# A change to a kernel

A Trainium2 kernel in raw Bass. Each change is traced through the code before it is run; then its result is given, and at the end why.

## The kernel

This version passes the check below. Parts that the changes do not touch are left out, as marked.

~~~python
from contextlib import ExitStack
import concourse.bass as bass
from concourse import mybir
F32 = mybir.dt.float32
F32R = mybir.dt.float32r
I32 = mybir.dt.int32
ALU = mybir.AluOpType
ACT = mybir.ActivationFunctionType
AX = mybir.AxisListType
P = 128
HEADS, HD = 16, 64
SCALE = 8.0
# ... lines 13 to 16 left out
class Chain:
    def __init__(self, eng, sem):
        self.eng, self.sem, self.n = eng, sem, 0
    def put(self, instruction):
        self.n += 1
        instruction.then_inc(self.sem, 1)
    def do(self, instruction):
        self.put(instruction)
        self.eng.wait_ge(self.sem, self.n)
def flamingo_block(nc, x, ctx_in, g_xattn, g_ffn, Wq, Wkv, Wo, null_kv, q_scale, k_scale,
                   ln_in_g, ln_in_b, ln_ctx_g, ln_ctx_b, ln_out_g, ln_out_b,
                   WmT, WpT, Wc1T, Wc2T, WqT, out):
    B, N, D = x.shape
    J = ctx_in.shape[1]
    KEYS = J + 1
    PACK = HEADS * KEYS
    KT = (PACK + P - 1) // P
    PAIRS = HEADS // 2
    INNER = HEADS * HD
    TILES = B * N // P
    TPB = TILES // B
    CT = 4
    CW = CT * P
    CH = TILES // CT
    CPB = CH // B
    DK = D // P
    FULL = WmT.shape[1]
    ITER = FULL // 3
    FT = ITER // P
# ... lines 46 to 52 stand in the diff
    NEW_MAX = R * ITER * B
    xt = x.rearrange("b (c k p) d -> p (b c k) d", p=P, k=CT)
    ot = out.rearrange("b (c k p) d -> (b c) p k d", p=P, k=CT)
    wm_v = WmT.rearrange("(k p) f -> p k f", p=P)
    wp_v = WpT.rearrange("(j p) c -> p j c", p=P)
    es = ExitStack()
    with es:
        def sem(name):
            return es.enter_context(nc.semaphore(name))
# ... lines 62 to 64 left out
        def place(name, shape, dt, offset=None):
            nbytes = 4
            for s in shape[1:]:
                nbytes *= s
            nbytes = (nbytes + 31) // 32 * 32
            if offset is None:
                offset = top[0]
                top[0] += nbytes
                assert top[0] <= END, (name, top[0], END)
            assert offset + nbytes <= END, name
            return nc.alloc_sbuf_tensor_at(name, shape, dt, offset=offset)
        es.enter_context(nc.sbuf_tensor("fence", [P, (END - LO) // 4 - 8], F32))
        SMALL = 1176
        ident = place("ident", [P, P], F32)
# ... lines 79 to 82 left out
        G = place("G", [P, D], F32)
        TB = place("TB", [P, D], F32)
# ... lines 85 to 88 left out
        rows = place("rows", [7, D], F32, o_rows)
        resid = place("resid", [P, TILES, D], F32)
        o_xn = top[0]
        XN = DK * QW * 4
        xnh, xnl = [], []
        for c in range(QC):
            xnh.append(place(f"xnh{c}", [P, DK, QW], F32R))
            xnl.append(place(f"xnl{c}", [P, DK, QW], F32R))
        o_xn1 = o_xn + QC * XN
        o_a = top[0]
# ... lines 99 to 104 stand in the diff
        VW = [place(f"VW{b}", [P, KT, 2, D], F32R, o_vw + 2 * VWB * b) for b in range(B)]
        VWh, VWl = ([VW[b][:, :, a, :] for b in range(B)] for a in range(2))
        top[0] += 2 * VWB * B
        o_wq = top[0]
        Wqh = place("Wqh", [P, DK, INNER], F32R)
        Wql = place("Wql", [P, DK, INNER], F32R)
        o_end = top[0]
        o_sq = top[0]
        sq_a = place("sq_a", [P, INNER], F32)
        z = place("z", [P, CT, D], F32)
        xf = place("xf", [P, DK, QW], F32)
        o_e = top[0]
        E = place("E", [P, 2, KT * P], F32)
        ph = place("ph", [P, KT, P], F32R)
        pl = place("pl", [P, KT, P], F32R)
        ob = place("ob", [P, 2, D], F32)
        u = place("u", [P, 2, D], F32)
        o_raw = top[0]
        wm_raw = place("wm_raw", [P, DK, ITER], F32)
        wp_raw = place("wp_raw", [P, FT, D], F32)
        o_top = top[0]
# ... lines 126 to 142 stand in the diff
        Wph = place("Wph", [P, FT, D], F32R, o_wq)
        Wpl = place("Wpl", [P, FT, D], F32R, o_wq + FT * D * 4)
        HW = FT * CW * 4
        hh_a = place("hh_a", [P, FT, CW], F32R, o_vw)
        hl_a = place("hl_a", [P, FT, CW], F32R, o_a)
        hh_b = place("hh_b", [P, FT, CW], F32R, o_a + 2 * AB)
        hl_b = place("hl_b", [P, FT, CW], F32R, o_vw + 2 * VWB)
        assert HW <= 2 * AB and HW + DK * CW * 4 <= 2 * VWB
        hh = [hh_a, hh_a, hh_b, hh_a]
        hl = [hl_a, hl_a, hl_b, hl_a]
        xch_a = place("xch_a", [P, DK, CW], F32R, o_vw + HW)
        xcl_a = place("xcl_a", [P, DK, CW], F32R, o_sq)
        xch_b = place("xch_b", [P, DK, CW], F32R, o_xn1)
        xcl_b = place("xcl_b", [P, DK, CW], F32R, o_xn1 + DK * CW * 4)
        xch = [xch_a, xch_a, xch_a, xch_b]
        xcl = [xcl_a, xcl_a, xcl_a, xcl_b]
        yo = place("yo", [P, 2, CT, D], F32, o_raw)
        w_c2 = place("w_c2", [P, FULL], F32, o_e)
        w_split = place("w_split", [P, FULL], F32R, o_e + FULL * 4)
        over = place("over", [P, FULL], F32, o_e + FULL * 4)
        assert 2 * HID == P and 2 * FULL * 4 <= o_raw - o_e
        ck = place("ck", [P, FULL], F32, o_xn1)
        assert FULL * 4 <= QC * XN
        ps = es.enter_context(nc.psum_tensor("ps", [P, 8, 512], F32))
# ... lines 167 to 190 left out
        nv = par[:, 6:7]
        qk = cols("qk", 1)
# ... lines 193 to 250 left out
        x_in = [sem(f"x_in{g}") for g in range(len(XG))]
        gate_in, wq_in, wk_in, wv_in, wo_in, wqT_in, ctx_dma, par_in, nullk_in, wm_in, wc_in = map(
            sem, ("gate_in", "wq_in", "wk_in", "wv_in", "wo_in", "wqT_in", "ctx_dma", "par_in", "nullk_in", "wm_in",
                  "wc_in"))
        y_out = [sem(f"y_out{c}") for c in range(CH)]
        y_last = sem("y_last")
        consts = sem("consts")
        zeroed = sem("zeroed")
        pool_chain, dve_chain, act_chain = sem("pool_chain"), sem("dve_chain"), sem("act_chain")
        tanh_done, g_done = sem("tanh_done"), sem("g_done")
        wq_hi, wq_lo = sem("wq_hi"), sem("wq_lo")
        nbc_ready = sem("nbc_ready")
        lv_ready, lr_guess = sem("lv_ready"), sem("lr_guess")
        nbx_ready, z_ready, z_more, pe_xT, xn_full, xn_hi, xn_lo = map(
            sem, ("nbx_ready", "z_ready", "z_more", "pe_xT", "xn_full", "xn_hi", "xn_lo"))
        pe_q, squared, ss_ready, rq_max, rq_guess, rq_ready = map(
            sem, ("pe_q", "squared", "ss_ready", "rq_max", "rq_guess", "rq_ready"))
        pe_scores, scaled, exped, den_ready, normed = map(
            sem, ("pe_scores", "scaled", "exped", "den_ready", "normed"))
        pe_pT, p_hi, p_lo = sem("pe_pT"), sem("p_hi"), sem("p_lo")
        pe_vw, o_copied, o_added, u_ready, x1_ready = map(sem, ("pe_vw", "o_copied", "o_added", "u_ready", "x1_ready"))
        var_ready, rs_guess, rs_ready = sem("var_ready"), sem("rs_guess"), sem("rs_ready")
        out_in = sem("out_in")
        gb_in, qk_ready, kss_ready, kr_guess = map(sem, ("gb_in", "qk_ready", "kss_ready", "kr_guess"))
        gb_ready = sem("gb_ready")
        filled, pe_par, z_first = sem("filled"), sem("pe_par"), sem("z_first")
        wm_hi, wm_lo, wp_hi, wp_lo = map(sem, ("wm_hi", "wm_lo", "wp_hi", "wp_lo"))
        zf_ready, pe_cT, xc_hi, xc_lo = map(sem, ("zf_ready", "pe_cT", "xc_hi", "xc_lo"))
        pe_h, h_hi, h_lo, pe_y, y_ready = map(sem, ("pe_h", "h_hi", "h_lo", "pe_y", "y_ready"))
        y_scaled, y_added = sem("y_scaled"), sem("y_added")
        cz_ready, pe_czT, cT_ready, pe_k, k_copied, k_squared, khat_ready = map(
            sem, ("cz_ready", "pe_czT", "cT_ready", "pe_k", "k_copied", "k_squared", "khat_ready"))
# ... lines 283 to 288 stand in the diff
            sem, ("g_w", "g_h", "g_relu", "g_y", "g_add", "g_small", "g_pe", "g_copy", "g_iota", "g_out", "g_sum",
                  "g_z", "g_turn"))
        G_PE = 1 + 2 * B + 1
        G_SMALL = 2 + B + 3
        held = sem("held")
        g_out2 = [sem(f"g_out{c}") for c in range(CH)]
        SG = [(0, 6), (6, 5), (11, 5)]
# ... lines 296 to 305 stand in the diff
        KBK = ((5, 6), (2, 3))
        XB = (4, 7, 0, 1, 6, 1, 1, 1)
        TURN = {1: 5, 3: 6, 5: 7}
        NORMS = {1: 1, 6: 2, 9: 3}
        def norms(t):
# ... lines 311 to 320 stand in the diff
                dve.wait_ge(y_out[c], 16)
            dve.wait_ge(y_last, 16)
            done, more, nov, nn = (gs[:, n:n + 1] for n in range(4))
# ... lines 324 to 332 left out
            for t in range(TILES):
# ... lines 334 to 336 left out
                dve.tensor_copy(gx[:, :, P * t:P * t + P], ps[:, t % 2, 0:D].rearrange("p (k n) -> p k n", k=DK)).then_inc(g_z, 1)
# ... lines 338 to 345 left out
            with dve.Fori(0, 3) as s:
                at = [2]
                def do(ins):
                    at[0] += 1
                    ins.then_inc(g_sum, 1)
                    dve.wait_ge(g_sum, s * K + at[0])
                do(dve.memset(gn[:, :, :], 0.0))
                dve.memset(gs[:, 30:31], 0.0)
                with dve.Fori(0, FTF) as j:
                    n0 = CH * (s * FTF + j)
                    for c in range(CH):
# ... lines 357 to 359 left out
                        src = ps[:, 4 + 2 * (c % 2):6 + 2 * (c % 2), :]
                        dve.tensor_tensor(dst, dst, src, ALU.add).then_inc(g_add, 1)
# ... lines 362 to 411 left out
        def _(sp):
# ... lines 413 to 417 left out
            sp.dma_start(Wkv_s[:, :, 0:INNER], wkv_v[:, :, 0:INNER]).then_inc(wk_in, 16)
# ... lines 419 to 422 left out
            for a, src in twice:
                sp.dma_start(rows[a:a + 1, 0:P].rearrange("o (s n) -> o s n", s=2),
                             src.unsqueeze(1).to_broadcast([1, 2, HD])).then_inc(par_in, 16)
            sp.dma_start(Wkv_s[:, :, INNER:], wkv_v[:, :, INNER:]).then_inc(wv_in, 16)
            x_load(1)
            sp.dma_start(wqT[:, :, :], WqT.rearrange("(i p) n -> p i n", p=P)).then_inc(wqT_in, 16)
            sp.dma_start(Wo_s[:, :, :], Wo.rearrange("(i p) n -> p i n", p=P)).then_inc(wo_in, 16)
# ... lines 430 to 439 left out
            sp.wait_ge(pe_vwp, len(VWJ))
# ... lines 441 to 473 left out
        def _(pool):
            do = Chain(pool, pool_chain).do
            do(pool.memset(ident[:, :], 0.0))
            pool.affine_select(out=ident[:, :], in_=ident[:, :], compare_op=ALU.not_equal, fill=1.0,
                               base=0, pattern=[[-1, P]], channel_multiplier=1).then_inc(consts, 1)
            with nc.allow_non_contiguous_dma(reason="the null key for every head"):
                for b in range(B):
# ... lines 481 to 490 stand in the diff
                pool.tensor_tensor(xnl[c][:, :, :], xf[:, :, :], xnh[c][:, :, :].bitcast(F32),
                                   ALU.subtract).then_inc(xn_lo, 1)
            def normalise(t):
                pool.wait_ge(den_ready, t + 1)
                pool.tensor_tensor(
                    E[:, t % 2, 0:PACK].rearrange("p (h j) -> p h j", h=HEADS),
                    E[:, t % 2, 0:PACK].rearrange("p (h j) -> p h j", h=HEADS),
                    rden[:, t % 2, :].unsqueeze(2).to_broadcast([P, HEADS, KEYS]),
# ... lines 499 to 507 left out
            def quarters(n):
                return [slice(n // 4 * i, n // 4 * i + n // 4) for i in range(4)]
            def wm_low(h):
                pool.wait_ge(wm_hi, h + 1)
                pool.wait_ge(pe_scores, 3 * (6 + 2 * h))
                for w in quarters(ITER):
                    pool.tensor_tensor(Wml[:, h, w], wm_raw[:, h, w], Wmh[:, h, w].bitcast(F32),
                                       ALU.subtract).then_inc(wm_lo, 1)
            def wp_low(h):
                pool.wait_ge(wp_hi, h + 1)
# ... lines 518 to 526 stand in the diff
                do(pool.memset(ones_b[HD * s:HD * s + HD, HD * s:HD * s + HD], 1.0))
            pool.iota(part_i[:, :], pattern=[[0, 1]], base=0, channel_multiplier=1).then_inc(g_iota, 1)
            xn_low(2)
            xn_low(3)
            pool.wait_ge(pe_vwp, len(VWJ))
            pool.memset(E[:, :, PACK:], 0.0).then_inc(zeroed, 1)
# ... lines 533 to 559 left out
            for w in thirds:
                pool.tensor_tensor(w_split[HID:, w], w_c2[HID:, w], w_split[HID:, w].bitcast(F32),
                                   ALU.subtract).then_inc(wc_cut, 1)
# ... lines 563 to 577 left out
        def _(act):
            for a, src in enumerate((ln_in_g, ln_in_b, ln_ctx_g, ln_ctx_b)):
                act.dma_start(rows[a:a + 1, :], src.rearrange("(o n) -> o n", o=1)).then_inc(gb_in, 16)
# ... lines 581 to 586 left out
            def root_guess(n, y, v, tt):
# ... lines 588 to 591 left out
                act.activation(y, tt, ACT.Exp, scale=-0.5).then_inc(lr_guess, 1)
# ... lines 593 to 598 left out
            def first_z(g, k0=0, k1=CT):
                act.wait_ge(nbx_ready, g + 1)
                if g:
                    act.wait_ge(pe_xT, 2)
                for t in range(CT * g + k0, CT * g + k1):
                    act.activation(z[:, t % CT, :], resid[:, t, :], ACT.Identity, scale=rs_x[:, t:t + 1],
                                   bias=nb_x[:, t:t + 1]).then_inc(z_first, 1)
            def context():
                act.wait_ge(nbc_ready, 1)
                act.activation(cz[:, 0, :], cx[:, 0, :], ACT.Identity, scale=rs_all[0:J, 0:1],
                               bias=nb_all[0:J, 0:1]).then_inc(cz_ready, 1)
            def context_turned():
                act.wait_ge(gb_ready, 1)
                act.wait_ge(pe_czT, 1)
                act.activation(cT[:, 0, :], ps[:, 5, 0:B * J], ACT.Identity,
                               scale=cx_gb[:, 0, 0:1], bias=cx_gb[:, 1, 0:1]).then_inc(cT_ready, 1)
            def wq_high(k):
                act.wait_ge(wq_in, 16)
                act.activation(Wqh[:, k, :], wq_raw[:, k, :], ACT.Copy).then_inc(wq_hi, 1)
            def keys(b, halves=(0, 1)):
                for n in halves:
                    act.wait_ge(pe_k, 2 * b + n + 1)
                    act.activation(kn[0:J, b, 512 * n:512 * n + 512], ps[0:J, KBK[b][n], :],
                                   ACT.Copy).then_inc(k_copied, 1)
            def squared_keys(b):
                act.wait_ge(k_copied, 2 * b + 2)
                act.wait_ge(nullk_in, 16 * B)
                act.activation(ksq[:, b, :], kn[:, b, :], ACT.Square).then_inc(k_squared, 1)
            def key_norms():
                act.wait_ge(kss_ready, 1)
                chain[0] += 1
                act.activation(krt, kss, ACT.Ln).then_inc(act_chain, 1)
                act.wait_ge(act_chain, chain[0])
# ... lines 632 to 659 stand in the diff
                act.activation(VWh[b][:, m:m + 2, :], ps[:, VW_BANK[n], :].rearrange("p (r c) -> p r c", r=2),
                               ACT.Copy).then_inc(vw_hi, 1)
            def xn_high(c):
                act.wait_ge(xn_full, DK * c + DK)
                act.activation(xnh[c][:, :, :], xf[:, :, :], ACT.Copy).then_inc(xn_hi, 1)
            def squares(i):
                act.wait_ge(pe_q, i + 1)
                if i > 1:
                    act.wait_ge(ss_ready, i - 1)
                b0 = QP[i][0]
                act.activation(sq[i % 2][:, :], ps[:, b0:b0 + 2, :].rearrange("p b n -> p (b n)"),
                               ACT.Square).then_inc(squared, 1)
            def query_norms(r):
# ... lines 673 to 677 left out
                act.activation(rq[:, HEADS * t0:HEADS * t1], rqt[:, 0:HEADS * (t1 - t0)], ACT.Exp,
                               scale=-0.5).then_inc(rq_guess, 1)
            def row_norms(t):
# ... lines 681 to 685 left out
                act.activation(rs_n[:, t, n0:n1], rt_n[:, par, n0:n1], ACT.Exp, scale=-0.5).then_inc(rs_guess, 1)
            def exps(t):
                act.wait_ge(scaled, 3 * t + 3)
                act.activation(E[:, t % 2, 0:PACK], E[:, t % 2, 0:PACK], ACT.Exp).then_inc(exped, 1)
            def attention_out(s):
# ... lines 691 to 693 left out
                act.activation(ob[:, s % 2, :], ps[:, BV, D:2 * D], ACT.Copy).then_inc(o_copied, 1)
# ... lines 695 to 704 left out
            def norm_x(c):
                act.wait_ge(nbx_ready, 2)
# ... lines 707 to 710 left out
            def probs_high(s, g):
# ... lines 712 to 716 left out
                act.activation(ph[:, k0:k1, :],
                               ps[:, BT[n % 2], 0:P * (k1 - k0)].rearrange("p (m t) -> p m t", t=P),
                               ACT.Copy).then_inc(p_hi, 1)
            def ffn_in(f, k0=0, k1=CT):
# ... lines 721 to 723 left out
                else:
                    act.wait_ge(pe_xT, QC)
# ... lines 726 to 729 left out
            def xc_high(f):
                for h in range(DK):
                    act.wait_ge(pe_cT, DK * f + h + 1)
                    act.activation(xch[f][:, h, :], ps[:, BCF[f][h], :], ACT.Copy).then_inc(xc_hi, 1)
# ... lines 734 to 738 left out
            def wm_high(h):
                act.wait_ge(wm_in, 32)
                act.wait_ge(pe_scores, 3 * 4)
                act.activation(Wmh[:, h, :], wm_raw[:, h, :], ACT.Copy).then_inc(wm_hi, 1)
            def wp_high(h):
                act.wait_ge(pe_q, TILES)
                act.activation(Wph[:, 4 * h:4 * h + 4, :], wp_raw[:, 4 * h:4 * h + 4, :], ACT.Copy).then_inc(wp_hi, 1)
# ... lines 746 to 751 left out
            first_z(0)
# ... lines 753 to 755 left out
            xn_high(0)
# ... lines 757 to 761 left out
            xn_high(1)
            values(2)
            squares(0)
            squares(1)
# ... lines 766 to 799 stand in the diff
            exps(0)
            xn_high(4)
            norm_x(5)
            squares(7)
            for t in range(1, TILES):
# ... lines 805 to 817 left out
                if t in TURN:
                    xn_high(TURN[t])
# ... lines 820 to 872 left out
            for n, bank in enumerate((0, 5, 3)):
                act.wait_ge(search_pe, 3 + n)
                act.activation(ck[:, ITER * n:ITER * n + ITER], ps[:, bank:bank + 2, :].rearrange("p b n -> p (b n)"),
                               ACT.Copy).then_inc(ck_copied, 1)
            act.wait_ge(tanh_done, 1)
            for t in range(9, TILES):
# ... lines 879 to 881 left out
                for cut in cuts(t):
                    act.activation(yo[:, t // CT % 2, t % CT, cut], ps[:, y_bank(t), cut], ACT.Copy,
                                   scale=tg[:, 1:2]).then_inc(y_scaled, 1)
            act.wait_ge(flag_ready, 1)
            go = act.value_load(flag[0:1, 0:1])
            with act.If(go > 0):
                with act.Fori(0, 3) as s:
                    with act.Fori(0, FTF) as j:
                        for c in range(CH):
# ... lines 891 to 893 left out
                            act.activation(ghm[:, c, :], ps[:, c, :], ACT.Relu,
                                           scale=gmask[:, 0, c // CPB, bass.ds(j, 1)]).then_inc(g_relu, 1)
                    for b in range(B):
                        act.wait_ge(g_pe, s * G_PE + 2 + 2 * b)
                        act.activation(grow[:, :], ps[:, 0:6, :].rearrange("p b n -> p (b n)"),
                                       ACT.Copy).then_inc(g_copy, 1)
# ... lines 900 to 902 left out
        def _(dve):
# ... lines 904 to 910 left out
            def scales():
                dve.wait_ge(pe_par, 2)
                do(dve.tensor_copy(par[:, 4:7], ps[:, 7, 20:23]))
                dve.tensor_scalar(qk, sc2[:, 0:1], sc2[:, 1:2], SCALE, ALU.mult, ALU.mult).then_inc(qk_ready, 1)
# ... lines 915 to 922 left out
            def context_norm():
# ... lines 924 to 928 left out
                dve.tensor_scalar(vr_x[0:J, 0, 0:B], mv_x[0:J, 0:B, 1], LN_EPS, None, ALU.add).then_inc(lv_ready, 1)
# ... lines 930 to 943 left out
            def first_norm():
# ... lines 945 to 949 left out
                dve.scalar_tensor_tensor(nb_all[:, B:B + CT], mv_x[:, B:B + CT, 0], -1.0, rs_all[:, B:B + CT],
                                         ALU.mult, ALU.mult).then_inc(nbx_ready, 1)
                dve.wait_ge(nbx_ready, 1)
# ... lines 953 to 957 left out
            def later_norm():
# ... lines 959 to 964 left out
                dve.scalar_tensor_tensor(nb_x[:, CT:], mv_x[:, :, 0], -1.0, rs_x[:, CT:],
                                         ALU.mult, ALU.mult).then_inc(nbx_ready, 1)
            def xn_whole(c):
                dve.wait_ge(pe_xT, c + 1)
                if c:
                    dve.wait_ge(xn_hi, c)
                    dve.wait_ge(xn_lo, c)
                for k in range(DK):
                    dve.tensor_scalar(xf[:, k, :], ps[:, XB[c], QW * k:QW * k + QW], in_gb[:, 0, k:k + 1],
                                      in_gb[:, 1, k:k + 1], ALU.mult, ALU.add).then_inc(xn_full, 1)
            def sum_squares(i):
                dve.wait_ge(squared, i + 1)
                dve.tensor_reduce(ss[:, HEADS * i:HEADS * i + HEADS], sq[i % 2][:, :].rearrange("p (h d) -> p h d", d=HD),
                                  AX.X, ALU.add).then_inc(ss_ready, 1)
# ... lines 979 to 990 left out
            def scale_scores(t, g):
                h0, n = SG[g]
                if g == 0:
                    dve.wait_ge(rq_ready, [i for i, (a, b) in enumerate(RG) if a <= t < b][0] + 1)
                    if t == 0:
                        dve.wait_ge(pe_vwp, len(VWJ))
                dve.wait_ge(pe_scores, 3 * t + g + 1)
                r = rq[:, HEADS * t + h0:HEADS * t + h0 + n]
                dve.tensor_tensor(
                    E[:, t % 2, KEYS * h0:KEYS * (h0 + n)].rearrange("p (h j) -> p h j", h=n),
                    ps[:, BS[g], 0:KEYS * n].rearrange("p (h j) -> p h j", h=n),
                    r.unsqueeze(2).to_broadcast([P, n, KEYS]), ALU.mult).then_inc(scaled, 1)
# ... lines 1003 to 1018 left out
            def add_halves(s):
                dve.wait_ge(o_copied, s + 1)
                dve.tensor_tensor(ob[:, s % 2, :], ps[:, BV, 0:D], ob[:, s % 2, :], ALU.add).then_inc(o_added, 1)
# ... lines 1022 to 1036 left out
            def probs_low(s, g):
# ... lines 1038 to 1042 left out
                dve.tensor_tensor(pl[:, k0:k1, :],
                                  ps[:, BT[n % 2], 0:P * (k1 - k0)].rearrange("p (m t) -> p m t", t=P),
                                  ph[:, k0:k1, :].bitcast(F32), ALU.subtract).then_inc(p_lo, 1)
            def xc_low(f):
                for h in range(DK):
                    dve.wait_ge(xc_hi, DK * f + h + 1)
# ... lines 1049 to 1060 stand in the diff
                    krt[:, HEADS * b:HEADS * b + HEADS], ksq[:, b, :].rearrange("p (h d) -> p h d", d=HD),
                    AX.X, ALU.add))
                if b == B - 1:
                    dve.tensor_scalar(kss, krt, NORM_EPS * NORM_EPS, None, ALU.max).then_inc(kss_ready, 1)
            def scale_keys():
                dve.wait_ge(kr_guess, 1)
                do(dve.tensor_tensor(krt, krk, krk, ALU.mult))
                do(dve.scalar_tensor_tensor(krt, krt, -0.5, kss, ALU.mult, ALU.mult))
                do(dve.scalar_tensor_tensor(krk, krt, 1.5, krk, ALU.add, ALU.mult))
                for b in range(B):
                    kv = kn[:, b, :].rearrange("p (h d) -> p h d", d=HD)
# ... lines 1072 to 1082 stand in the diff
                dve.tensor_tensor(VWl[b][:, m:m + 2, :], ps[:, VW_BANK[n], :].rearrange("p (r c) -> p r c", r=2),
                                  VWh[b][:, m:m + 2, :].bitcast(F32), ALU.subtract).then_inc(vw_lo, 1)
            def hidden_low(n):
                f, j = n // FT, n % FT
                dve.wait_ge(h_hi, n + 1)
                dve.scalar_tensor_tensor(hl[f][:, j, :], ps[:, hidden_bank(n), :], 0.0,
                                         hh[f][:, j, :].bitcast(F32), ALU.max, ALU.subtract).then_inc(h_lo, 1)
            def add_ffn(t):
# ... lines 1091 to 1094 left out
                dve.scalar_tensor_tensor(yo[:, f % 2, k, :], ps[:, y_bank(t), 0:D], tg[:, 1:2],
# ... lines 1096 to 1104 left out
            def wq_low(h):
                dve.wait_ge(wq_hi, h + 1)
                dve.tensor_tensor(Wql[:, h, :], wq_raw[:, h, :], Wqh[:, h, :].bitcast(F32),
                                  ALU.subtract).then_inc(wq_lo, 1)
            def xn_low(c):
                dve.wait_ge(xn_hi, c + 1)
                dve.tensor_tensor(xnl[c][:, :, :], xf[:, :, :], xnh[c][:, :, :].bitcast(F32),
                                  ALU.subtract).then_inc(xn_lo, 1)
# ... lines 1113 to 1119 left out
            xn_whole(0)
# ... lines 1121 to 1124 left out
            xn_whole(1)
            scale_keys()
            sum_squares(0)
            later_stats(1)
            later_stats(2)
            null_values()
            sum_squares(1)
# ... lines 1132 to 1160 stand in the diff
            scale_scores(0, 1)
            scale_scores(0, 2)
            xn_whole(4)
            sum_exps(0)
            sum_squares(7)
            for t in range(1, TILES):
# ... lines 1167 to 1173 left out
                if t == TPB + 1:
                    sum_squares(TILES - 1)
# ... lines 1176 to 1247 left out
            bm, lo, w, pid, thr, cnt, ind, c_old, c_new, met = (srch[:, n:n + 1] for n in range(10))
# ... lines 1249 to 1258 left out
            dve.tensor_tensor(r_lo[:, :].rearrange("p (b h) -> p b h", b=B), r_wide,
                              r_hi[:, :].bitcast(F32).rearrange("p (b h) -> p b h", b=B),
                              ALU.subtract).then_inc(search_dve, 1)
# ... lines 1262 to 1292 left out
        def _(pe):
            def three(dst, lh, ll, rh, rl, first, last):
                pe.matmul(dst, lh, rh, start=first, stop=False)
                pe.matmul(dst, lh, rl, start=False, stop=False)
                return pe.matmul(dst, ll, rh, start=False, stop=last)
            def turn_x(c):
# ... lines 1299 to 1301 left out
                    pe.wait_ge(z_more, QT * (c - 4) + QT)
                if c == 1:
                    pe.wait_ge(qk_ready, 1)
# ... lines 1305 to 1311 stand in the diff
                    for k in range(QT):
                        at = QW * h + P * k
                        mm = pe.transpose(ps[:, XB[c], at:at + P], z[:, (QT * c + k) % CT, P * h:P * h + P], ident[:, :])
                mm.then_inc(pe_xT, 1)
            def queries(i, halves=(0, 1)):
                c, k0 = i // QT, P * (i % QT)
                if 0 in halves:
                    if i % QT == 0:
                        pe.wait_ge(xn_hi, c + 1)
                        pe.wait_ge(xn_lo, c + 1)
                    if i == 1:
                        pe.wait_ge(k_copied, 4)
# ... lines 1324 to 1330 stand in the diff
                        pe.wait_ge(squared, i)
                if 1 in halves and i in (8, 10, 12):
                    pe.wait_ge(xn_full, DK * (6 + (i - 8) // 2))
                for n in halves:
                    for k in range(DK):
                        if i == 0 and n == 0:
                            pe.wait_ge(wq_lo, k + 1)
                        w = slice(512 * n, 512 * n + 512)
# ... lines 1339 to 1342 left out
            def turn_gains():
                pe.wait_ge(gb_in, 16 * 4)
                pe.transpose(ps[:, 7, 0:4], rows[0:4, 0:P], ident[0:4, 0:4])
                pe.transpose(ps[:, 7, 7:11], rows[0:4, P:2 * P], ident[0:4, 0:4]).then_inc(pe_par, 1)
            def turn_scales():
                pe.wait_ge(par_in, 16 * 3)
                pe.transpose(ps[:, 7, 16:23], rows[0:7, 0:P], ident[0:7, 0:7]).then_inc(pe_par, 1)
# ... lines 1350 to 1356 left out
            def keys(b):
                pe.wait_ge(cT_ready, DK)
                pe.wait_ge(wk_in, 16)
                for n in range(2):
                    for k in range(DK):
                        mm = pe.matmul(ps[0:J, KBK[b][n], :], cT[:, k, J * b:J * b + J],
                                       Wkv_s[:, k, 512 * n:512 * n + 512], start=k == 0, stop=k == DK - 1)
                    mm.then_inc(pe_k, 1)
            def values():
                pe.wait_ge(wv_in, 16)
                for g, (i0, n) in enumerate(VG):
                    if g < 2:
                        pe.wait_ge(k_copied, g + 1)
                    else:
                        pe.wait_ge(xn_full, DK)
                    for i in range(n):
                        for k in range(DK):
                            at = INNER + P * (i0 + i)
                            mm = pe.matmul(ps[:, VBK[g], B * J * i:B * J * i + B * J], Wkv_s[:, k, at:at + P],
                                           cT[:, k, :], start=k == 0, stop=k == DK - 1)
                    mm.then_inc(pe_v, 1)
            def key_turns(b):
                pe.wait_ge(khat_ready, b + 1)
# ... lines 1380 to 1430 stand in the diff
                w = slice(KEYS * h0, KEYS * (h0 + n))
                for k in range(DK):
                    mm = three(ps[:, BS[g], 0:KEYS * n], xnh[c][:, k, k0:k0 + P], xnl[c][:, k, k0:k0 + P],
                               Ah[b][:, k, w], Al[b][:, k, w], k == 0, k == DK - 1)
                mm.then_inc(pe_scores, 1)
            def attend(s, g):
# ... lines 1437 to 1443 left out
                for m in range(*PG[g]):
                    pe.matmul(ps[:, BV, :], ph[:, m, :], VW[b][:, m, :, :].rearrange("p a c -> p (a c)"),
                              start=m == 0, stop=False)
                    mm = pe.matmul(ps[:, BV, 0:D], pl[:, m, :], VWh[b][:, m, :], start=False, stop=m == KT - 1)
                if g == len(PG) - 1:
                    mm.then_inc(pe_vw, 1)
            def turn_probs(s, g):
                if s < 0:
                    return
                n = len(PG) * s + g
# ... lines 1454 to 1460 stand in the diff
                            pe.wait_ge(xc_lo, DK * f + DK)
                if n >= 2:
                    pe.wait_ge(p_lo, n - 1)
                k0, k1 = PG[g]
                for m in range(k0, k1):
                    mm = pe.transpose(ps[:, BT[n % 2], P * (m - k0):P * (m - k0) + P],
                                      E[:, s % 2, P * m:P * m + P], ident[:, :])
                mm.then_inc(pe_pT, 1)
            def turn_ffn_in(f, after):
# ... lines 1470 to 1472 left out
                elif f == 2:
# ... lines 1474 to 1476 left out
                for h in range(DK):
                    for k in range(CT):
                        mm = pe.transpose(ps[:, BCF[f][h], P * k:P * k + P], z[:, k, P * h:P * h + P], ident[:, :])
# ... lines 1480 to 1500 left out
            def project(t, halves=(0, 1)):
# ... lines 1502 to 1520 left out
                for j in range(FT // 2 * halves[0], FT // 2 * (halves[-1] + 1)):
                    if t >= 8:
                        pe.wait_ge(h_lo, FT * f + j + 1)
                    w = slice(P * k, P * k + P)
                    mm = three(ps[:, y_bank(t), 0:D], hh[f][:, j, w], hl[f][:, j, w],
# ... lines 1526 to 1528 left out
            def keep_busy(n):
                for _ in range(n):
                    pe.transpose(ps[:, 0, 0:P], ident[:, :], ident[:, :])
# ... lines 1532 to 1542 left out
            values()
            queries(0)
            queries(1)
# ... lines 1546 to 1575 stand in the diff
            queries(7)
            for t in range(1, TILES):
                for g in range(3):
# ... lines 1579 to 1587 left out
                elif n is not None:
                    hidden_tile(n)
                elif y is not None:
# ... lines 1591 to 1749 left out
~~~

## The check

Each version is built for the chip and then run in the instruction-level simulator with its race detector on. The run must end, and the outputs must be finite and agree with the reference within bounds. A version can fail by a data race, a semaphore race, a deadlock, NaN or inf, wrong values, a read of memory that it has not written, or a refusal by the build. The simulator fills memory that was never written with NaN and refuses most reads of bytes that still belong to an earlier tile. The race detector takes semaphore waits and drains, with what follows from them, as order. Queue order serves between TensorE's matmuls and transposes, except in the row-tile case below; on another engine it does not order a compute instruction's write after an earlier compute instruction's read, whatever the distance. It also counts as data races, when nothing orders them, two engines on one PSUM bank and 32-partition quadrant, reads included; two matmuls from different row tiles of one tiling mode into one bank and quadrant; and two Pool instructions in which different Q7 cores both read or both write the same 16 partitions, the cores being counted from each operand's start partition. A wait on an engine's compute instruction covers its earlier compute instructions. Most reads of SBUF or PSUM bytes last written under another tensor's name are refused, padding included.

## Change 1, to the kernel above

~~~diff
--- before.py
+++ after.py
@@ -46,7 +46,6 @@
     FTF = FULL // P
     HID = Wc1T.shape[1]
     PAIRW = 2 * KEYS
-    PADW = P + PAIRW + P
     QT = 2
     QW = QT * P
     QC = TILES // QT
@@ -99,6 +98,7 @@
         AB = DK * PACK * 4
         Ah = [place(f"Ah{b}", [P, DK, PACK], F32R, o_a + 2 * AB * b) for b in range(B)]
         Al = [place(f"Al{b}", [P, DK, PACK], F32R, o_a + 2 * AB * b + AB) for b in range(B)]
+        A_all = place("A_all", [P, B, 2, DK, PACK], F32R, o_a)
         top[0] += 2 * AB * B
         o_vw = top[0]
         VWB = KT * D * 4
@@ -126,17 +126,19 @@
         sq = (sq_a, place("sq_b", [P, INNER], F32))
         wq_raw = place("wq_raw", [P, DK, INNER], F32, o_vw)
         Wkv_s = place("Wkv_s", [P, DK, 2 * INNER], F32, o_vw + 8192)
-        wqT = place("wqT", [P, PAIRS, D], F32, o_vw + 3 * 8192)
-        ksq = place("ksq", [KEYS, B, INNER], F32, o_vw + 4 * 8192)
+        wqT = place("wqT", [P, PAIRS, D], F32, o_vw + 4 * 8192)
+        ksq = place("ksq", [KEYS, B, INNER], F32, o_vw + 3 * 8192)
         kn = place("kn", [KEYS, B, INNER], F32, o_a)
         cT = place("cT", [P, DK, B * J], F32, o_a + 2 * AB)
         cx = place("cx", [J, B, D], F32, o_a + 2 * AB + 2048)
         cz = place("cz", [J, B, D], F32, o_a + 2 * AB + 4096)
-        KB = place("KB", [P, B, PAIRS, PAIRW], F32, o_xn1 + QC * XN - B * PAIRS * PAIRW * 4)
-        assert B * PAIRS * PAIRW * 4 <= (QC - 2) * XN
-        VB = place("VB", [P, PAIRS, B, PADW], F32, o_e)
-        Wo_s = place("Wo_s", [P, PAIRS, D], F32, o_e + PAIRS * B * PADW * 4)
-        assert o_e + PAIRS * B * PADW * 4 + PAIRS * D * 4 <= o_top
+        HB = PAIRS * PAIRW * 4
+        KB = place("KB", [P, PAIRS, B, KEYS], F32, o_xn1 + QC * XN - HB)
+        assert HB <= (QC - 2) * XN
+        VB = place("VB", [P, PAIRS, B, KEYS], F32, o_e)
+        Wo_s = place("Wo_s", [P, PAIRS, D], F32, o_e + HB)
+        VWT = place("VWT", [P, DK, B, KT * P], F32, o_e + HB + PAIRS * D * 4)
+        assert o_e + HB + PAIRS * D * 4 + DK * B * KT * P * 4 <= o_top
         Wmh = place("Wmh", [P, DK, ITER], F32R, o_xn)
         Wml = place("Wml", [P, DK, ITER], F32R, o_xn + DK * ITER * 4)
         assert 2 * DK * ITER * 4 <= QC * XN
@@ -283,6 +285,7 @@
         pe_kT, kb_put, pe_a, a_hi, a_lo = map(sem, ("pe_kT", "kb_put", "pe_a", "a_hi", "a_lo"))
         pe_v, vb_ready, nullv_put, pe_vwp, vw_hi, vw_lo = map(
             sem, ("pe_v", "vb_ready", "nullv_put", "pe_vwp", "vw_hi", "vw_lo"))
+        pe_wv, wv_put = sem("pe_wv"), sem("wv_put")
         search_pe, search_dve, ck_copied, flag_ready, wc_cut = map(
             sem, ("search_pe", "search_dve", "ck_copied", "flag_ready", "wc_cut"))
         g_w, g_h, g_relu, g_y, g_add, g_small, g_pe, g_copy, g_iota, g_out, g_sum, g_z, g_turn = map(
@@ -296,10 +299,9 @@
         VG = [(0, 3), (3, 3), (6, 2)]
         VBK = (5, 6, 4)
         PG = [(k0, min(k0 + 4, KT)) for k0 in range(0, KT, 4)]
-        AG = len(VG)
-        AJ = [(b, k, g) for b in range(B) for k in range(DK) for g in range(AG)]
-        A_BANK = (7, 5, 6, 4, 7, 5, 6, 4, 7, 5, 6, 4)
-        VWJ = [(b, m) for b in range(B) for m in range(0, KT, 2)]
+        AJ = [(g, k) for g in range(len(VG)) for k in range(DK)]
+        JB = [((7, 5), (6, 4))[n % 2] for n in range(len(AJ))]
+        VWJ = [(b, m) for m in range(0, KT, 2) for b in range(B)]
         VW_BANK = [(2, 3)[n % 2] for n in range(len(VWJ))]
         QP = [(0, 1), (2, 3), (2, 3)] + [(0, 1)] * (TILES - 3)
         KTB = ((6, 4), (0, 1))
@@ -311,10 +313,13 @@
             return 1 if t < TILES + 2 else 2, 3 if t >= 3 else 2
         def hidden_bank(n):
             return BH[n % 2] if n < 2 * FT else BH[n % 4]
-        def kb_block(b, g, s):
-            return KB[HD * s:HD * s + HD, b, 4 * g:4 * g + 4, KEYS * s:KEYS * s + KEYS]
-        def kt_block(b, g, half):
-            return ps[half, KTB[b][g], 0:4 * KEYS].rearrange("p (i j) -> p i j", i=4)
+        def heads_out(n, s):
+            pairs = VG[AJ[n][0]][1]
+            return ps[:, JB[n][s], 0:pairs * PAIRW].rearrange("p (i b j) -> p b i j", i=pairs, b=B)
+        def heads_in(tensor, n, s):
+            i0, pairs = VG[AJ[n][0]]
+            return tensor[:, :, PAIRW * i0:PAIRW * (i0 + pairs)].rearrange(
+                "p b (i s j) -> p b s i j", i=pairs, s=2)[:, :, s, :, :]
         block = es.enter_context(nc.Block())
         def general_dve(dve):
             for c in range(CH):
@@ -481,10 +486,7 @@
                     pool.dma_start(kn[J:KEYS, b, :].rearrange("o (h d) -> o h d", h=HEADS),
                                    null_kv[0:1, :].unsqueeze(1).to_broadcast([1, HEADS, HD])).then_inc(nullk_in, 16)
             pool.wait_ge(pe_czT, 1)
-            pool.memset(KB[:, :, :, :], 0.0).then_inc(zeroed, 1)
-            pool.wait_ge(nbx_ready, 1)
-            for i in range(0, PAIRS - 4, 2):
-                pool.memset(VB[:, i:i + 2, :, :], 0.0).then_inc(zeroed, 1)
+            pool.memset(VWT[:, :, :, PACK:], 0.0).then_inc(zeroed, 1)
             def xn_low(c):
                 pool.wait_ge(xn_full, DK * c + DK)
                 pool.wait_ge(xn_hi, c + 1)
@@ -518,9 +520,6 @@
                 for j in range(4 * h, 4 * h + 4):
                     pool.tensor_tensor(Wpl[:, j, :], wp_raw[:, j, :], Wph[:, j, :].bitcast(F32),
                                        ALU.subtract).then_inc(wp_lo, 1)
-            pool.wait_ge(xn_lo, 1)
-            for i in range(PAIRS - 4, PAIRS, 2):
-                pool.memset(VB[:, i:i + 2, :, :], 0.0).then_inc(zeroed, 1)
             xn_low(1)
             do(pool.memset(ones_b[:, :], 0.0))
             for s in range(2):
@@ -632,28 +631,27 @@
                 act.activation(krk, krt, ACT.Exp, scale=-0.5).then_inc(kr_guess, 1)
             def values(g):
                 i0, n = VG[g]
-                act.wait_ge(zeroed, 1 + (i0 + n + 1) // 2)
                 act.wait_ge(pe_v, g + 1)
-                src = ps[:, VBK[g], 0:n * B * J].rearrange("p (i b j) -> p i b j", i=n, b=B)
-                for s in range(2):
-                    half = slice(HD * s, HD * s + HD)
-                    at = P + KEYS * s
-                    act.activation(VB[half, i0:i0 + n, :, at:at + J], src[half, :, :, :], ACT.Copy).then_inc(vb_ready, 1)
+                act.activation(VB[:, i0:i0 + n, :, 0:J],
+                               ps[:, VBK[g], 0:n * B * J].rearrange("p (i b j) -> p i b j", i=n, b=B),
+                               ACT.Copy).then_inc(vb_ready, 1)
             def key_blocks(b):
-                act.wait_ge(zeroed, 1)
                 act.wait_ge(qk_ready, 1)
                 for g in range(2):
                     act.wait_ge(pe_kT, PAIRS * b + 4 * g + 4)
-                    for s in range(2):
-                        half = slice(HD * s, HD * s + HD)
-                        act.activation(kb_block(b, g, s), kt_block(b, g, half), ACT.Copy,
-                                       scale=qk[half, :]).then_inc(kb_put, 1)
+                    act.activation(KB[:, 4 * g:4 * g + 4, b, :],
+                                   ps[:, KTB[b][g], 0:4 * KEYS].rearrange("p (i j) -> p i j", i=4), ACT.Copy,
+                                   scale=qk).then_inc(kb_put, 1)
             def a_high(n):
-                b, k, g = AJ[n]
-                i0, i1 = VG[g][0], VG[g][0] + VG[g][1]
-                act.wait_ge(pe_a, n + 1)
-                act.activation(Ah[b][:, k, PAIRW * i0:PAIRW * i1], ps[:, A_BANK[n], 0:PAIRW * (i1 - i0)],
-                               ACT.Copy).then_inc(a_hi, 1)
+                act.wait_ge(pe_a, 2 * n + 2)
+                for s in range(2):
+                    act.activation(heads_in(A_all[:, :, 0, AJ[n][1], :], n, s), heads_out(n, s),
+                                   ACT.Copy).then_inc(a_hi, 1)
+            def wo_out(n):
+                act.wait_ge(pe_wv, 2 * n + 2)
+                for s in range(2):
+                    act.activation(heads_in(VWT[:, AJ[n][1], :, :], n, s), heads_out(n, s),
+                                   ACT.Copy).then_inc(wv_put, 1)
             def values_out(n):
                 b, m = VWJ[n]
                 act.wait_ge(pe_vwp, n + 1)
@@ -766,34 +764,33 @@
             key_blocks(0)
             key_blocks(1)
             squares(2)
-            for n in range(3):
-                a_high(n)
+            a_high(0)
             later_norm()
             first_z(1, 0, 2)
+            a_high(1)
             squares(3)
+            wo_out(0)
+            first_z(1, 2, 4)
+            wo_out(1)
+            values_out(0)
+            values_out(1)
+            a_high(2)
+            xn_high(2)
             a_high(3)
-            values_out(0)
-            first_z(1, 2, 4)
-            for n in range(4, 7):
-                a_high(n)
-            values_out(1)
-            a_high(7)
-            xn_high(2)
-            a_high(8)
-            values_out(2)
             query_norms(0)
-            a_high(9)
             xn_high(3)
-            a_high(10)
-            a_high(11)
-            for n in range(3, 5):
+            wo_out(2)
+            wo_out(3)
+            squares(4)
+            for n in range(2, 6):
                 values_out(n)
-            squares(4)
-            for n in range(5, 7):
-                values_out(n)
+            a_high(4)
+            a_high(5)
             squares(5)
+            wo_out(4)
+            wo_out(5)
             norm_x(4)
-            for n in range(7, 10):
+            for n in range(6, 10):
                 values_out(n)
             squares(6)
             tanh_of_gates()
@@ -1049,12 +1046,8 @@
                     dve.tensor_tensor(xcl[f][:, h, :], ps[:, BCF[f][h], :],
                                       xch[f][:, h, :].bitcast(F32), ALU.subtract).then_inc(xc_lo, 1)
             def null_values():
-                dve.wait_ge(zeroed, 1 + PAIRS // 2)
-                for s in range(2):
-                    half = slice(HD * s, HD * s + HD)
-                    at = P + KEYS * s + J
-                    dve.tensor_copy(VB[half, :, :, at:at + 1].rearrange("p i b o -> p (i b) o"),
-                                    nv[half, :].unsqueeze(1).to_broadcast([HD, PAIRS * B, 1])).then_inc(nullv_put, 1)
+                dve.tensor_copy(VB[:, :, :, J:KEYS].rearrange("p i b o -> p (i b) o"),
+                                nv.unsqueeze(1).to_broadcast([P, PAIRS * B, 1])).then_inc(nullv_put, 1)
             def key_sums(b):
                 dve.wait_ge(k_squared, b + 1)
                 do(dve.tensor_reduce(
@@ -1072,11 +1065,12 @@
                     dve.tensor_tensor(kv, kv, krk[:, HEADS * b:HEADS * b + HEADS].unsqueeze(2).to_broadcast(
                         [KEYS, HEADS, HD]), ALU.mult).then_inc(khat_ready, 1)
             def a_low(n):
-                b, k, g = AJ[n]
-                i0, i1 = VG[g][0], VG[g][0] + VG[g][1]
-                dve.wait_ge(a_hi, n + 1)
-                dve.tensor_tensor(Al[b][:, k, PAIRW * i0:PAIRW * i1], ps[:, A_BANK[n], 0:PAIRW * (i1 - i0)],
-                                  Ah[b][:, k, PAIRW * i0:PAIRW * i1].bitcast(F32), ALU.subtract).then_inc(a_lo, 1)
+                k = AJ[n][1]
+                for s in range(2):
+                    dve.wait_ge(a_hi, 2 * n + s + 1)
+                    dve.tensor_tensor(heads_in(A_all[:, :, 1, k, :], n, s), heads_out(n, s),
+                                      heads_in(A_all[:, :, 0, k, :], n, s).bitcast(F32),
+                                      ALU.subtract).then_inc(a_lo, 1)
             def values_low(n):
                 b, m = VWJ[n]
                 dve.wait_ge(vw_hi, n + 1)
@@ -1132,29 +1126,24 @@
             later_stats(3)
             later_norm()
             sum_squares(2)
-            for n in range(4):
-                a_low(n)
-            values_low(0)
+            a_low(0)
+            a_low(1)
             sum_squares(3)
             sums_max(0)
-            for n in range(4, 7):
-                a_low(n)
+            values_low(0)
             values_low(1)
             xn_whole(2)
-            a_low(7)
-            a_low(8)
-            values_low(2)
+            a_low(2)
+            xn_whole(3)
+            a_low(3)
             query_norms(0)
-            xn_whole(3)
-            for n in range(9, 12):
-                a_low(n)
-            for n in range(3, 5):
+            sum_squares(4)
+            for n in range(2, 6):
                 values_low(n)
-            sum_squares(4)
-            for n in range(5, 7):
-                values_low(n)
+            a_low(4)
+            a_low(5)
             sum_squares(5)
-            for n in range(7, 10):
+            for n in range(6, 10):
                 values_low(n)
             sum_squares(6)
             scale_scores(0, 0)
@@ -1305,7 +1294,7 @@
                 elif c == 2:
                     pe.wait_ge(squared, 4)
                 elif c == 4:
-                    pe.wait_ge(a_lo, 11)
+                    pe.wait_ge(wv_put, 2 * len(AJ))
                 elif c >= 5:
                     pe.wait_ge(squared, TPB + 2 * (c - 5))
                 for h in range(DK):
@@ -1324,7 +1313,7 @@
                     elif i == 2:
                         pe.wait_ge(squared, 2)
                     elif i == 3:
-                        pe.wait_ge(kb_put, 4 * B)
+                        pe.wait_ge(kb_put, 2 * B)
                     elif i == 4:
                         pe.wait_ge(xn_full, DK * 4)
                     else:
@@ -1380,51 +1369,65 @@
                 for i in range(PAIRS):
                     if i == 0:
                         if b == 0:
-                            pe.wait_ge(vb_ready, 4)
+                            pe.wait_ge(vb_ready, 2)
                         else:
                             pe.wait_ge(squared, 1)
                     elif i == 4 and b == 0:
-                        pe.wait_ge(vb_ready, 6)
+                        pe.wait_ge(vb_ready, 3)
                     pe.transpose(ps[:, KTB[b][i // 4], KEYS * (i % 4):KEYS * (i % 4) + KEYS],
                                  kn[:, b, P * i:P * i + P], ident[0:KEYS, 0:KEYS]).then_inc(pe_kT, 1)
             def wq_times_keys(n):
-                b, k, g = AJ[n]
-                i0, ni = VG[g]
+                g, k = AJ[n]
+                i0, pairs = VG[g]
                 if n == 0:
                     pe.wait_ge(wqT_in, 16)
-                if k == 0 and g == 0:
-                    pe.wait_ge(kb_put, 4 * b + 4)
+                    pe.wait_ge(kb_put, 2 * B)
+                    pe.wait_ge(xn_full, DK * 2)
+                elif n >= 2:
+                    pe.wait_ge(wv_put, 2 * n - 2)
+                for i in range(i0, i0 + pairs):
+                    for s in range(2):
+                        half, at = slice(HD * s, HD * s + HD), PAIRW * (i - i0)
+                        mm = pe.matmul(ps[:, JB[n][s], at:at + PAIRW], wqT[half, i, P * k:P * k + P],
+                                       KB[half, i, :, :].rearrange("p b j -> p (b j)"), start=True, stop=True)
+                        if i == i0 + pairs - 1:
+                            mm.then_inc(pe_a, 1)
+            def wo_times_values(n):
+                g, k = AJ[n]
+                i0, pairs = VG[g]
                 if n == 0:
-                    pe.wait_ge(xn_full, DK * 2)
-                elif n >= 4:
-                    pe.wait_ge(a_lo, n - 3)
-                for i in range(i0, i0 + ni):
-                    at = PAIRW * (i - i0)
-                    mm = pe.matmul(ps[:, A_BANK[n], at:at + PAIRW], wqT[:, i, P * k:P * k + P], KB[:, b, i, :],
-                                   start=True, stop=True)
-                mm.then_inc(pe_a, 1)
-            def values_times_wo(n):
+                    pe.wait_ge(vb_ready, len(VG))
+                    pe.wait_ge(nullv_put, 1)
+                    pe.wait_ge(wo_in, 16)
+                pe.wait_ge(a_lo, 2 * n + 2)
+                for i in range(i0, i0 + pairs):
+                    for s in range(2):
+                        half, at = slice(HD * s, HD * s + HD), PAIRW * (i - i0)
+                        mm = pe.matmul(ps[:, JB[n][s], at:at + PAIRW], Wo_s[half, i, P * k:P * k + P],
+                                       VB[half, i, :, :].rearrange("p b j -> p (b j)"), start=True, stop=True)
+                        if i == i0 + pairs - 1:
+                            mm.then_inc(pe_wv, 1)
+            def turn_values(n):
                 b, m = VWJ[n]
+                last = (min(P * (m + 2), PACK) - 1) // KEYS
+                g = [n for n, (i0, pairs) in enumerate(VG) if 2 * i0 <= last < 2 * (i0 + pairs)][0]
+                pe.wait_ge(wv_put, 2 * DK * (g + 1))
                 if n == 0:
-                    pe.wait_ge(vb_ready, 2 * len(VG))
-                    pe.wait_ge(nullv_put, 2)
-                    pe.wait_ge(wo_in, 16)
+                    pe.wait_ge(zeroed, 1)
                     pe.wait_ge(squared, 3)
                 elif n >= 2:
                     pe.wait_ge(vw_lo, n - 1)
                 for r in range(2):
-                    lo, hi = P * (m + r), min(P * (m + r) + P, PACK)
-                    pairs = [i for i in range(PAIRS) if PAIRW * i < hi and PAIRW * (i + 1) > lo]
-                    for i in pairs:
-                        at = P + lo - PAIRW * i
-                        mm = pe.matmul(ps[:, VW_BANK[n], D * r:D * r + D], VB[:, i, b, at:at + P],
-                                       Wo_s[:, i, :], start=i == pairs[0], stop=i == pairs[-1])
+                    for k in range(DK):
+                        at = D * r + P * k
+                        mm = pe.transpose(ps[:, VW_BANK[n], at:at + P], VWT[:, k, b, P * (m + r):P * (m + r) + P],
+                                          ident[:, :])
                 mm.then_inc(pe_vwp, 1)
             def scores(t, g):
                 c, k0, b = t // QT, P * (t % QT), t // TPB
                 h0, n = SG[g]
                 if t == 0:
-                    pe.wait_ge(a_lo, len(AJ))
+                    pe.wait_ge(a_lo, 2 * len(AJ))
                     pe.wait_ge(vw_lo, len(VWJ))
                 else:
                     pe.wait_ge(scaled, 3 * t - 2 + g)
@@ -1454,7 +1457,7 @@
                 if g == 0:
                     pe.wait_ge(normed, s + 1)
                     if s == 0:
-                        pe.wait_ge(zeroed, 2 + PAIRS // 2)
+                        pe.wait_ge(zeroed, 2)
                         pe.wait_ge(xn_full, DK * 5)
                     for f, after in enumerate((8, 12)):
                         if s == after:
@@ -1546,30 +1549,30 @@
             key_turns(0)
             key_turns(1)
             queries(2)
-            for n in range(3):
-                wq_times_keys(n)
+            wq_times_keys(0)
+            wq_times_keys(1)
             queries(3)
-            wq_times_keys(3)
-            values_times_wo(0)
-            for n in range(4, 7):
-                wq_times_keys(n)
-            values_times_wo(1)
+            wo_times_values(0)
+            wo_times_values(1)
             turn_x(2)
             turn_x(3)
-            wq_times_keys(7)
-            wq_times_keys(8)
-            values_times_wo(2)
-            for n in range(9, 12):
-                wq_times_keys(n)
-            for n in range(3, 5):
-                values_times_wo(n)
+            turn_values(0)
+            turn_values(1)
+            wq_times_keys(2)
+            wq_times_keys(3)
             queries(4)
-            for n in range(5, 7):
-                values_times_wo(n)
+            wo_times_values(2)
+            wo_times_values(3)
+            for n in range(2, 6):
+                turn_values(n)
+            wq_times_keys(4)
+            wq_times_keys(5)
             queries(5)
-            for n in range(7, 10):
-                values_times_wo(n)
+            wo_times_values(4)
+            wo_times_values(5)
             queries(6)
+            for n in range(6, 10):
+                turn_values(n)
             for g in range(3):
                 scores(0, g)
             turn_x(4)
~~~

### Trace

1. Hunks in order.
 - `PADW` is removed.
 - `A_all` [P, B, 2, DK, PACK] is added at `o_a`; `Ah[b]`, `Al[b]` stay as separate `place` calls on the same bytes.
 - `wqT` and `ksq` swap offsets. `KB` and `VB` become compact. `VWT` is added after `Wo_s`.
 - Semaphores `pe_wv`, `wv_put` are added.
 - `AJ` becomes 6 jobs with bank pairs `JB`; `VWJ` alternates b; `heads_out`, `heads_in` are new views.
 - Pool: the `KB`/`VB` memsets go, a `VWT` pad memset comes.
 - ACT: `values`, `key_blocks`, `a_high` change; `wo_out` is new; the schedule moves.
 - DVE: `null_values`, `a_low` and the schedule change.
 - PE: `turn_x(4)`, `queries(3)`, `key_turns`, `wq_times_keys`, the `a_lo` wait in `scores` and the `zeroed` wait in `turn_probs` change; `wo_times_values` and `turn_values` are new; the schedule moves.

2. Sizes. The old `VB` loops and ten `values_out` jobs fit B=2, KT=10, D=256, DK=2, so KEYS lies in 73 to 80. Three pairs take 6·KEYS ≤ 480 fp32, inside one 512-column bank.

3. Are the new 64-row matmuls in conflict across row tiles? `JB[n][s]` sends s=0 to bank 7 or 6 and s=1 to bank 5 or 4, so partitions 0-63 and 64-127 never share a bank. The one-bank rule holds and each matmul is a complete `start=True, stop=True` group on its own columns. Closed by `JB[n][s]`.

4. Bank reuse.
 - n=0 takes banks 7 and 5. Bank 7's `turn_x(1)` data is read by `xn_whole(1)`, covered by `pe.wait_ge(xn_full, DK * 2)`. Bank 5's values are covered by `vb_ready` ≥ 3 in `key_turns`.
 - n=1 takes 6 and 4, read by `key_blocks(0)`, covered by `kb_put` ≥ 4.
 - `wo_times_values(n)` reuses the pair after `a_lo` ≥ 2n+2.
 - `wq_times_keys(2)` waits `wv_put` ≥ 2, n=5 waits 8, which is `wo_out(3)`.
 - `turn_x(4)` into bank 6 waits `wv_put` 12, all of them.
 These reuses are ordered.

5. Could ACT and DVE meet on one bank in `a_high`/`a_low`? DVE waits `a_hi` ≥ 2n+s+1, so it reads bank s only after ACT has left it; ACT is then on the other bank of the pair or elsewhere. No conflict arises.

6. Deadlock, followed on four queues. PE runs wq 0, wq 1, queries 3, wo 0, wo 1, turn_x 2 and 3, turn_values 0 and 1. ACT gives `squares(3)` before `wo_out(0)`; `turn_x(2)` needs `squared` 4, already posted. `turn_values(0)` covers heads up to 255//KEYS = 3, so g=0 and `wv_put` ≥ 4, given by `wo_out(1)`. Middle: n=2 reaches head 6 (or 6 to 7), g=1, `wv_put` ≥ 8, given by `wo_out(3)` before PE's n=2. Last group: n=6 reaches head 12 or more, g=2, `wv_put` ≥ 12, after `wo_out(5)`. DVE's `values_low` order matches. `queries(6)` needs `squared` 6, given by `squares(5)` ahead of `wo_out(4)`. No cycle appears in the printed lines.

7. Swapped `wqT`/`ksq`. VWB = 10·256·4 = 10240, so `VW[1]` starts at 20480. `wqT` at 32768 to 40960 meets `VW[1]` m=6 to 9, jobs n=7 and n=9. Those are written after `pe_vwp` ≥ 8, and `turn_values(7)` follows `wq_times_keys(5)` on PE. `ksq` meets m=2 to 5, jobs 3 and 5; it was read in `key_sums`, long before via `kss_ready`. This closes.

8. `VWT` pads: `pool.memset(VWT[:, :, :, PACK:], 0.0)` gives `zeroed` 1, and `turn_values(0)` waits for it. The later E memset makes 2, matching `pe.wait_ge(zeroed, 2)`, and it comes after `pe_vwp` 10. `VWT` data columns come from `wo_out` under the same name. `VB` columns 0:J come from `values`, column J from `null_values`, waited by `vb_ready` 3 and `nullv_put` 1. `KB` is fully written by `key_blocks` with KEYS columns for both b. Space: with KEYS at most 80 the end is at most 5120+8192+20480 = 33792 bytes above `o_e`, under the old 8·2·PADW·4+8192, and an assert covers it. Other users of those bytes stand in omitted lines.

9. Operands: `heads_in` and `heads_out` give three free dimensions (b, i, j), which fits the three 3-D patterns of a DVE tensor-tensor that the Trainium skill describes on its scalar operands page. A single PSUM input is used by DVE. Nothing illegal is seen.

10. The aliased pair at `o_a`: under which name is each byte written and read? Writers now are `act.activation(heads_in(A_all[:, :, 0, AJ[n][1], :], n, s), ...)` and `dve.tensor_tensor(heads_in(A_all[:, :, 1, k, :], n, s), ...)`, both naming `A_all`. The reader in `scores` is unchanged: `Ah[b][:, k, w], Al[b][:, k, w]`. Are `Ah`, `Al` views of `A_all`? No: `Ah = [place(f"Ah{b}", ...)]` makes separate tensors, unlike `VWh, VWl`, which are slices of `VW[b]`.

11. Do the addresses agree? `A_all` index (b, a, k, col) sits at 2·AB·b + AB·a, exactly `Ah[b]` and `Al[b]`, so the numbers would be right. The check, however, refuses most reads of bytes last written under another tensor's name. No printed line writes under `Ah` or `Al` before `scores(0, 0)`. The first scores matmul reads `xnh` against `Ah0` after `a_lo` ≥ 12, when every one of those bytes was last written as `A_all`.

12. Ranking. The order of banks, semaphores and queues closes in the printed lines. The stale-name read at `scores(0, 0)` is reached on every schedule, since the `a_lo` wait forces all the `A_all` writes first. The forecast is a refusal of that read as bytes belonging to another tensor.

Verdict before the run: it reads memory that it has not written, or goes out of bounds (chance of passing: 6 in 100).

### Result

The version read memory that it had not written, or went out of bounds.

~~~text
RuntimeError: Attempt to read data for sbuf tensor Ah0_77 (id: 35) accessed memory that's potentially conflicting with
  - A_all_81 (line 74, 
~~~

## Trying a fix

Steps 10 and 11 found this fault. `Ah0_77` (id 35) is the tensor from `place(f"Ah{b}", ...)` at b=0, which `scores` reads; `A_all_81` wrote the same bytes. The line number 74 belongs to the `A_all_81` entry, and the message is cut after it.

~~~diff
--- before.py
+++ after.py
@@ -97,7 +97,6 @@
         o_a = top[0]
         AB = DK * PACK * 4
-        Ah = [place(f"Ah{b}", [P, DK, PACK], F32R, o_a + 2 * AB * b) for b in range(B)]
-        Al = [place(f"Al{b}", [P, DK, PACK], F32R, o_a + 2 * AB * b + AB) for b in range(B)]
         A_all = place("A_all", [P, B, 2, DK, PACK], F32R, o_a)
+        Ah, Al = ([A_all[:, b, a, :, :] for b in range(B)] for a in range(2))
         top[0] += 2 * AB * B
         o_vw = top[0]
~~~

`Ah[b]` and `Al[b]` become slices of `A_all`, as `VWh` and `VWl` are of `VW[b]`, so `scores` reads under the name that `a_high` and `a_low` write. Addresses, shapes and the space total stay as they were. The risk is a second fault behind the refusal: a race over the bytes of `VWT`, whose neighbours' loads stand in left-out lines, or a left-out wait that still uses an old count. The printed waits close, so a pass is likely. Chance of passing: 85 in 100.

The patched version passed the check.

The run confirms that slices of `A_all` end the refusal and that no second fault lay behind it in the simulator; the patched version was not run on a chip. The patch adds no order and changes no address, so the program does the same as before and only the check is quiet. It gives up no overlap and no part of the change. The risks the forecast named over left-out lines did not show.

## Why change 1 failed

The deciding rule comes from the check: most reads of bytes last written under another tensor's name are refused, matching addresses or not. In the kernel before the change, `a_high` and `a_low` wrote through `Ah[b]` and `Al[b]`, the same tensors that `scores` reads, and that protected these lines. By the code, a chip would read the right values in either version; only the checker objects (not run on one).

The trace in hindsight. The forecast was right, by the real cause. Steps 10 and 11 decided it, and both hold: step 10 contrasted separate `place` calls with the `VWh, VWl` slices, and step 11 showed that the addresses agree while the name does not. Recounted: VWB 10240, `wqT` over m=6 to 9 of `VW[1]`, the 33792-byte bound at KEYS = 80, and 12 for `a_lo` all hold.

The patched version keeps the bank pairs, waits and queue orders of steps 3 to 9, so its pass settles those doubts for the simulator. KEYS in 73 to 80 in step 2 is inferred, since J is not printed. Steps 6 and 8 rested partly on left-out lines, as they said.

To carry over. When a change adds a second allocation over existing bytes and moves the writers to it, check that every read of bytes which those writers wrote last goes through that same tensor or a slice of it, even where the addresses match exactly. A read under the old name is accepted again once its bytes have been rewritten under that name.
